# A change to a kernel

A Trainium2 kernel in Tile for eight cores. Each change is traced through the code before it is run; then its result is given, and at the end why.

## The inputs

From the reference program:

~~~python
kernel_name = 'mk_seq_preln_d1_jaxref_r4_333e51'
~~~

The reference program's inputs, by name, type and shape, before any split over the cores:

~~~text
L0_attn_u: bfloat16 [8, 1024, 256]
L0_attn_W_in: bfloat16 [2088, 256]
L0_attn_conv_w: bfloat16 [544, 1, 4]
L0_attn_conv_b: bfloat16 [544]
L0_attn_dt_bias: bfloat16 [8]
L0_attn_A_log: bfloat16 [8]
L0_attn_D_param: bfloat16 [8]
L0_attn_ln_gamma: bfloat16 [512]
L0_attn_ln_beta: bfloat16 [512]
L0_attn_W_gate: bfloat16 [512, 512]
L0_attn_b_gate: bfloat16 [512]
L0_attn_W_out: bfloat16 [256, 1024]
L0_ffn_W_fc: bfloat16 [1024, 256]
L0_ffn_ln_w: bfloat16 [1024]
L0_ffn_ln_b: bfloat16 [1024]
L0_ffn_W_proj: bfloat16 [256, 1024]
~~~

## The kernel

This version passes the check below.

~~~python
import contextlib
import concourse.bass as bass
from concourse import mybir
from concourse.kernels.custom_comms.operand import get_peer_info
from concourse.libnrt import ArmIdentity
BF = mybir.dt.bfloat16
F32 = mybir.dt.float32
ALU = mybir.AluOpType
AF = mybir.ActivationFunctionType
P = 128
T = 1024
NT = 8
D = 256
DI = 512
H = 8
N = 16
HID = 1024
PIECES = (2, 2, 1, 1, 1, 1)
def input_shard_spec():
    return {"L0_attn_u": (("core_a", "core_b", "hbm"), None, None)}
def kernel(tc, ins, outs):
    nc = tc.nc
    V, S, G, PE, SP = nc.vector, nc.scalar, nc.gpsimd, nc.tensor, nc.sync
    MM = PE.matmul
    u = ins["L0_attn_u"]
    W_in = ins["L0_attn_W_in"]
    conv_w = ins["L0_attn_conv_w"]
    conv_b = ins["L0_attn_conv_b"]
    out = outs[0]
    X = mybir.AxisListType.X
    with contextlib.ExitStack() as es:
        per = es.enter_context(tc.sbuf_pool(name="per", bufs=1))
        wk = es.enter_context(tc.sbuf_pool(name="wk", bufs=2))
        psm = es.enter_context(tc.psum_pool(name="psm", bufs=1))
        early = contextlib.ExitStack()
        pa = early.enter_context(tc.sbuf_pool(name="pa", bufs=1))
        wk3 = early.enter_context(tc.sbuf_pool(name="wk3", bufs=3))
        BANKS = {"g": 2, "x": 2, "y": 2, "s": 1, "t": 1}
        def bank(shape, dt, tag):
            return psm.tile(shape, dt, name=tag, bufs=BANKS[tag])
        def pt(name, shape, dt=BF):
            return per.tile(shape, dt, name=name)
        def pe_(name, shape, dt=BF):
            return pa.tile(shape, dt, name=name)
        def row(ap1d):
            return ap1d.unsqueeze(0).broadcast_to((P, ap1d.shape[0]))
        S.preload_act_table_set("natural_log_exp_and_others")
        U = pt("U", [P, NT, D])
        for q in range(4):
            SP.dma_start(out=U[:, q * 2:(q + 1) * 2, :], in_=u[0, q * 256:(q + 1) * 256, :].rearrange("(i p) d -> p i d", p=P))
        WbT = pe_("WbT", [P, 2, 48])
        SP.dma_start_transpose(out=WbT[:], in_=W_in[2040:2088, :])
        WxT = pe_("WxT", [P, 2, DI])
        SP.dma_start_transpose(out=WxT[:], in_=W_in[1536:2048, :])
        brow = pe_("brow", [P, 552])
        V.memset(brow[:].bitcast(F32), 0.0)
        S.dma_start(out=brow[0:1, 544:552], in_=ins["L0_attn_dt_bias"][:].unsqueeze(0))
        S.dma_start(out=brow[0:1, 0:544], in_=conv_b[:].unsqueeze(0))
        cwbc = pe_("cwbc", [P, 32, 4])
        S.dma_start(out=cwbc[:].rearrange("p c k -> p (c k)"), in_=row(conv_w[DI:DI + 32, 0, :].rearrange("c k -> (c k)")))
        alog = pt("alog", [P, H])
        S.dma_start(out=alog[:], in_=row(ins["L0_attn_A_log"][:]))
        cw = pe_("cw", [P, 4, 4])
        S.dma_start(out=cw[:], in_=conv_w[0:DI, 0, :].rearrange("(b p) k -> p b k", p=P))
        dpar = pt("dpar", [P, H])
        S.dma_start(out=dpar[:], in_=row(ins["L0_attn_D_param"][:]))
        WzT = pe_("WzT", [P, 2, 1024])
        SP.dma_start_transpose(out=WzT[:, :, DI:2 * DI], in_=W_in[DI:2 * DI, :])
        SP.dma_start_transpose(out=WzT[:, :, 0:DI], in_=W_in[0:DI, :])
        vr = pt("vr", [P, P])
        V.memset(vr[:].bitcast(F32), 0.0)
        r0 = 0
        for nm, n in (("L0_attn_ln_gamma", 4), ("L0_attn_ln_beta", 4), ("L0_attn_b_gate", 4), ("L0_ffn_ln_w", 8), ("L0_ffn_ln_b", 8)):
            SP.dma_start(out=vr[r0:r0 + n, :], in_=ins[nm][:].rearrange("(b p) -> b p", p=P))
            r0 += n
        WfT = pt("WfT", [P, 2, HID])
        SP.dma_start_transpose(out=WfT[:], in_=ins["L0_ffn_W_fc"][:, :])
        WpT = pt("WpT", [P, 8, D])
        SP.dma_start_transpose(out=WpT[:], in_=ins["L0_ffn_W_proj"][:, :])
        WgT = pt("WgT", [P, 4, DI])
        SP.dma_start_transpose(out=WgT[:], in_=ins["L0_attn_W_gate"][:, :])
        WoT = pt("WoT", [P, 8, D])
        SP.dma_start_transpose(out=WoT[:], in_=ins["L0_attn_W_out"][:, :])
        onesb = pt("onesb", [P, P])
        G.memset(onesb[:], 1.0)
        warm = bank([P, 4, P], F32, "g")
        for _ in range(20):
            MM(warm[:], onesb[:], onesb[:].unsqueeze(1).broadcast_to((P, 4, P)), start=True, stop=True)
        ident = pt("ident", [P, P])
        G.affine_select(ident[:], onesb[:], pattern=[[-1, P]], compare_op=ALU.is_equal, fill=0.0, base=0, channel_multiplier=1)
        epsb = pt("epsb", [P, 1], F32)
        G.memset(epsb[:], 1e-5)
        mhalf = pt("mhalf", [P, 4], F32)
        G.memset(mhalf[:], -0.5)
        zt = pt("zt", [P, 8])
        G.memset(zt[:].bitcast(F32), 0.0)
        onesf = pt("onesf", [P, P], F32)
        G.memset(onesf[:], 1.0)
        T80 = pe_("T80", [P, NT, 80])
        G.memset(T80[:].rearrange("p a b -> p (a b)").bitcast(F32), 0.0)
        tri = pe_("tri", [P, P], F32)
        G.affine_select(tri[:], onesf[:], pattern=[[1, P]], compare_op=ALU.is_ge, fill=0.0, base=0, channel_multiplier=-1)
        W4 = pe_("W4", [P, 2, 4, 32])
        hmask = pt("hmask", [P, H], F32)
        G.affine_select(hmask[:], onesf[:, 0:H], pattern=[[-N, H]], compare_op=ALU.is_ge, fill=0.0, base=0, channel_multiplier=1)
        G.affine_select(hmask[:], hmask[:], pattern=[[N, H]], compare_op=ALU.is_ge, fill=0.0, base=N - 1, channel_multiplier=-1)
        sel = []
        for nm, bases in (("selv", (0, 8)), ("selc", (64, 72))):
            parts = []
            for j, b0 in enumerate(bases):
                t = pt(f"{nm}{j}", [P, H], F32)
                G.affine_select(t[:], onesf[:, 0:H], pattern=[[-1, H]], compare_op=ALU.is_equal, fill=0.0, base=-b0, channel_multiplier=1)
                parts.append(t)
            G.tensor_tensor(parts[0][:], parts[0][:], parts[1][:], op=ALU.add)
            sel.append(parts[0])
        selv, selc = sel
        lsel = pt("lsel", [P, 2], F32)
        G.affine_select(lsel[:, 0:1], onesf[:, 0:1], pattern=[[0, 1]], compare_op=ALU.is_ge, fill=0.0, base=-64, channel_multiplier=1)
        G.affine_select(lsel[:, 1:2], onesf[:, 0:1], pattern=[[0, 1]], compare_op=ALU.is_ge, fill=0.0, base=15, channel_multiplier=-1)
        BC80 = pe_("BC80", [P, 2, NT, 80])
        G.memset(BC80[:].rearrange("p a b c -> p (a b c)").bitcast(F32), 0.0)
        bmask = pe_("bmask", [P, H, 64])
        G.tensor_copy(bmask[:], hmask[:].unsqueeze(2).broadcast_to((P, H, 64)))
        dI = pe_("dI", [P, H, P])
        G.tensor_tensor(dI[:], ident[:].unsqueeze(1).broadcast_to((P, H, P)), dpar[:].unsqueeze(2).broadcast_to((P, H, P)), op=ALU.mult)
        xnT = pe_("xnT", [P, 2, 3 + T])
        mv1 = pt("mv1", [P, NT, 2], F32)
        lv1 = pt("lv1", [P, NT], F32)
        rs1 = pt("rs1", [P, NT], F32)
        nm1 = pt("nm1", [P, 4], F32)
        xpT = pe_("xpT", [P, 4, 3 + T])
        mlpT = pt("mlpT", [P, 4, T])
        x0T = mlpT
        cwf = pe_("cwf", [P, 4, 4], F32)
        diag = pe_("diag", [P, 4, 4, P])
        c3 = lambda name, dt=F32: per.tile([P, NT, H], dt, name=name)
        def mkdiag(lo_, hi_):
            for j in range(lo_, hi_):
                V.tensor_scalar(diag[:, j // 4, j % 4, :], ident[:], cwf[:, j // 4, j % 4:j % 4 + 1], None, op0=ALU.mult)
        def proj(wcol, Wt, hf, tag):
            pp = bank([P, 512], F32, tag)
            for dk in range(2):
                MM(pp[:], Wt[:, dk, wcol:wcol + P], xnT[:, dk, 3 + hf * 512:3 + (hf + 1) * 512], start=(dk == 0), stop=(dk == 1))
            return pp
        def xevac(b, hf, pp):
            with tc.issue_after(lins.ins):
                S.copy(xpT[:, b, 3 + hf * 512:3 + (hf + 1) * 512], pp[:])
        man = contextlib.ExitStack()
        man.enter_context(tc.manual_schedule(engines={mybir.EngineType.DVE, mybir.EngineType.Activation}))
        V.memset(xnT[:, :, 0:3], 0.0)
        V.memset(xpT[:, :, 0:3], 0.0)
        aneg = per.tile([P, H], F32, name="aneg")
        xns = []
        def stats(i):
            st = wk.tile([P, 6], F32, name="bnst", bufs=4)
            V.bn_stats(st[:], U[:, i, :])
            return st
        def lnexp(sl_):
            S.activation(lv1[:, sl_], mv1[:, sl_, 1], AF.Ln, bias=epsb[:])
            S.activation(rs1[:, sl_], lv1[:, sl_], AF.Exp, scale=-0.5)
        def norm_act(i):
            xn = wk.tile([P, D], BF, name="xn", bufs=6)
            S.activation(xn[:], U[:, i, :], AF.Identity, scale=rs1[:, i:i + 1], bias=nm1[:, i:i + 1])
            return xn
        def norm_dve(i):
            xn = wk.tile([P, D], BF, name="xn", bufs=6)
            V.tensor_scalar(xn[:], U[:, i, :], mv1[:, i, 0:1], rs1[:, i:i + 1], op0=ALU.subtract, op1=ALU.mult)
            return xn
        sts = []
        for i in range(NT):
            sts.append(stats(i))
            if i in (1, 2, 3):
                V.bn_aggr(mv1[:, i - 1, :], sts[i - 1][:])
            if i == 3:
                V.bn_aggr(mv1[:, 3, :], sts[3][:])
                lnexp(slice(0, 4))
            if i in (5, 6):
                V.bn_aggr(mv1[:, i - 1, :], sts[i - 1][:])
            if i == 5:
                V.scalar_tensor_tensor(nm1[:], mv1[:, 0:4, 0], -1.0, rs1[:, 0:4], op0=ALU.mult, op1=ALU.mult)
                xns = [norm_act(0), norm_act(1)]
        V.bn_aggr(mv1[:, 6, :], sts[6][:])
        V.bn_aggr(mv1[:, 7, :], sts[7][:])
        lnexp(slice(4, 8))
        xns += [norm_act(2), norm_dve(3)]
        def xpose(tp, ii, xn):
            for dk in range(2):
                PE.transpose(tp[:, dk, ii * P:(ii + 1) * P], xn[:, dk * P:(dk + 1) * P], ident[:])
        tps = [bank([P, 2, 512], BF, "x") for _ in range(2)]
        for ii in range(4):
            xpose(tps[0], ii, xns[ii])
        V.tensor_copy(cwf[:], cw[:])
        for ii in range(4):
            xpose(tps[1], ii, norm_dve(4 + ii))
        S.copy(xnT[:, :, 3:515], tps[0][:])
        for dk in range(2):
            V.tensor_tensor(W4[:, dk, :, :], WbT[:, dk, 8:40].unsqueeze(1).broadcast_to((P, 4, 32)),
                            cwbc[:].rearrange("p c k -> p k c"), op=ALU.mult)
        V.tensor_copy(xnT[:, :, 515:1027], tps[1][:])
        mkdiag(0, 4)
        dtp = bank([P, NT, H], F32, "s")
        for i in range(NT):
            MM(dtp[:, i, :], onesb[:], brow[:, 544:552], start=True, stop=False)
            for dk in range(2):
                MM(dtp[:, i, :], xnT[:, dk, i * P + 3:i * P + 3 + P], WbT[:, dk, 40:48], start=False, stop=(dk == 1))
        S.activation(aneg[:], alog[:], AF.Exp)
        dtx = dtp[:]
        ab = c3("ab")
        S.activation(ab[:], dtx, AF.Abs)
        mkdiag(4, 8)
        ee = c3("ee")
        S.activation(ee[:], ab[:], AF.Exp, scale=-1.0)
        sl = c3("sl")
        S.activation(sl[:], ee[:], AF.Ln, bias=1.0)
        dt = c3("dt")
        V.scalar_tensor_tensor(dt[:], dtx, 0.0, sl[:], op0=ALU.max, op1=ALU.add)
        a = c3("a")
        V.scalar_tensor_tensor(a[:], dt[:], -1.0, aneg[:].unsqueeze(1).broadcast_to((P, NT, H)), op0=ALU.mult, op1=ALU.mult)
        dtc = c3("dtc")
        V.tensor_scalar(dtc[:], dt[:], 1e-19, None, op0=ALU.max)
        lnd = c3("lnd")
        S.activation(lnd[:], dtc[:], AF.Ln)
        mkdiag(8, 10)
        cump = bank([P, 2, NT * H], F32, "y")
        MM(cump[:, 0, :], tri[:], a[:].rearrange("p c h -> p (c h)"), start=True, stop=True)
        MM(cump[:, 1, :], onesf[:], a[:].rearrange("p c h -> p (c h)"), start=True, stop=True)
        cum = cump[:, 0, :].rearrange("p (c h) -> p c h", h=H)
        tot = cump[:, 1, :].rearrange("p (c h) -> p c h", h=H)
        wv = c3("wv")
        V.tensor_tensor(wv[:], lnd[:], cum, op=ALU.subtract)
        V.tensor_copy(T80[:, :, 0:8], cum)
        V.tensor_copy(T80[:, :, 64:72], wv[:])
        V.tensor_tensor(T80[:, :, 8:16], cum, T80[:, :, 0:8], op=ALU.subtract)
        V.tensor_tensor(T80[:, :, 72:80], wv[:], T80[:, :, 64:72], op=ALU.subtract)
        hlp = bank([80, T], BF, "t")
        for c in range(NT):
            PE.transpose(hlp[:, c * P:(c + 1) * P], T80[:, c, :], ident[:])
        we = c3("we")
        V.tensor_tensor(we[:], wv[:], tot, op=ALU.add)
        tsel = c3("tsel")
        V.tensor_tensor(tsel[:], tot, hmask[:].unsqueeze(1).broadcast_to((P, NT, H)), op=ALU.mult)
        ecum = c3("ecum", BF)
        S.activation(ecum[:], cum, AF.Exp)
        dsum = pt("dsum", [P, NT], F32)
        V.tensor_reduce(dsum[:], tsel[:], op=ALU.add, axis=X)
        HL = pe_("HL", [80, T])
        L = pe_("L", [80, T])
        for hf in range(2):
            ts = slice(hf * 512, (hf + 1) * 512)
            hins = V.tensor_copy(HL[:, ts], hlp[:, ts])
            lins = S.activation(L[:, ts], hlp[:, ts], AF.Identity, scale=lsel[0:80, 0:1], bias=lsel[0:80, 1:2])
        man.close()
        R = pe_("R", [80, H, T])
        E = pe_("E", [P, NT, H, P])
        def mkR(h, hf):
            ts = slice(hf * 512, (hf + 1) * 512)
            V.tensor_scalar(R[:, h, ts], HL[:, ts], selv[0:80, h:h + 1], selc[0:80, h:h + 1], op0=ALU.mult, op1=ALU.add)
        def epj(c, j):
            ep = bank([P, 512], F32, "yyx"[(c + j) % 3])
            MM(ep[:], L[:, c * P:(c + 1) * P], R[:, j * 4:(j + 1) * 4, c * P:(c + 1) * P], start=True, stop=True)
            S.activation(E[:, c, j * 4:(j + 1) * 4, :].rearrange("p h t -> p (h t)"), ep[:], AF.Exp)
            Ej = E[:, c, j * 4:(j + 1) * 4]
            G.affine_select(Ej, Ej, pattern=[[0, 4], [1, P]], compare_op=ALU.is_ge, fill=0.0, base=0, channel_multiplier=-1)
        def x0proj(b):
            for hf in range(2):
                pp = proj(DI + b * P, WzT, hf, "g")
                V.tensor_copy(x0T[:, b, hf * 512:(hf + 1) * 512], pp[:])
        for h in range(4):
            mkR(h, 0)
        bcp = bank([P, NT, 32], F32, "s")
        for i in range(NT):
            MM(bcp[:, i, :], onesb[:], brow[:, 512:544], start=True, stop=False)
            for k in range(4):
                for dk in range(2):
                    MM(bcp[:, i, :], xnT[:, dk, i * P + k:i * P + k + P], W4[:, dk, k, :], start=False, stop=(k == 3 and dk == 1))
        xproj = lambda b, hf: xevac(b, hf, proj(b * P, WxT, hf, "g"))
        for hf in range(2):
            xproj(0, hf)
        for c in range(4):
            epj(c, 0)
        for h in range(4, 8):
            mkR(h, 0)
        bcs = pe_("bcs", [P, NT, 32], F32)
        sg = pe_("sg", [P, NT, 32], F32)
        bins = V.tensor_copy(bcs[:], bcp[:])
        S.activation(sg[:], bcs[:], AF.Exp, scale=-1.0)
        S.activation(sg[:], sg[:], AF.Ln, bias=1.0)
        S.activation(sg[:], sg[:], AF.Exp, scale=-1.0)
        wend = c3("wend", BF)
        S.activation(wend[:], we[:], AF.Exp)
        BC = pe_("BC", [P, NT, 32])
        V.tensor_tensor(BC[:], bcs[:], sg[:], op=ALU.mult)
        for j in range(2):
            V.tensor_copy(BC80[:, j, :, 0:N], BC[:, :, j * N:(j + 1) * N])
        dec = pt("dec", [P, NT], F32)
        S.activation(dec[:], dsum[:], AF.Exp)
        for hf in range(2):
            xproj(1, hf)
        for c in range(4):
            epj(c, 1)
        for h in range(4):
            mkR(h, 1)
        with tc.issue_after(hins.ins):
            mkdiag(10, 16)
        for hf in range(2):
            xproj(2, hf)
        for c in range(4, 8):
            epj(c, 0)
        for h in range(4, 8):
            mkR(h, 1)
        for hf in range(2):
            xproj(3, hf)
        Bw = pe_("Bw", [P, NT, H, N])
        Cw = pe_("Cw", [P, NT, H, N])
        for dst, o, wgt in ((Cw, N, ecum), (Bw, 0, wend)):
            G.tensor_tensor(dst[:], BC[:, :, o:o + N].unsqueeze(2).broadcast_to((P, NT, H, N)), wgt[:].unsqueeze(3).broadcast_to((P, NT, H, N)), op=ALU.mult)
        bT = pe_("bT", [80, 2, T])
        CwT = pe_("CwT", [P, T])
        CB = pe_("CB", [P, NT, P])
        def mulM(c):
            (G if c >= 6 else V).tensor_tensor(E[:, c], E[:, c], CB[:, c, :].unsqueeze(1).broadcast_to((P, H, P)), op=ALU.mult)
        for j in range(2):
            tp = bank([80, T], BF, "t")
            for c in range(NT):
                PE.transpose(tp[:, c * P:(c + 1) * P], BC80[:, j, c, :], ident[:])
            V.tensor_copy(bT[:, j, :], tp[:])
        for c in range(4, 8):
            epj(c, 1)
        x0proj(0)
        for g in range(2):
            cbp = bank([P, 4, P], F32, "s")
            for cc in range(4):
                c = g * 4 + cc
                MM(cbp[:, cc, :], bT[:, 0, c * P:(c + 1) * P], bT[:, 1, c * P:(c + 1) * P], start=True, stop=True)
            V.tensor_copy(CB[:, g * 4:(g + 1) * 4, :], cbp[:])
        mulM(0)
        mulM(1)
        x0proj(1)
        mulM(2)
        tp = bank([P, T], BF, "t")
        for c in range(NT):
            PE.transpose(tp[:, c * P:(c + 1) * P], Cw[:, c].rearrange("p h n -> p (h n)"), ident[:])
        V.tensor_copy(CwT[:], tp[:])
        mulM(3)
        x0proj(2)
        mulM(4)
        x0proj(3)
        vp = bank([P, P], BF, "s")
        PE.transpose(vp[:], vr[:], ident[:])
        vecf = pt("vecf", [P, 28], F32)
        vins = V.tensor_copy(vecf[:], vp[:, 0:28])
        hbg = pt("hbg", [P, 4], F32)
        V.tensor_scalar(hbg[:], vecf[:, 8:12], 0.5, None, op0=ALU.mult)
        thr = pt("thr", [P, 4], F32)
        Wq = pt("Wq", [P, 8, D])
        lo = pe_("lo", [P, 1024])
        lbt = pe_("lbt", [P, 8])
        bsum = pt("bsum", [P, D], F32)
        wsm = pt("wsm", [P, D], F32)
        asum = pt("asum", [P, 4], F32)
        def absum():
            for w in range(2):
                flat = (WfT, WpT)[w][:].rearrange("p a b -> p (a b)")
                for j in range(2):
                    S.activation(lo[:], flat[:, j * 1024:(j + 1) * 1024], AF.Abs, accum_out=asum[:, 2 * w + j:2 * w + j + 1])
        def quant_thr():
            gp = bank([P, 2], F32, "t")
            av = asum[:].rearrange("p (w j) -> p w j", j=2)
            for j in range(2):
                MM(gp[:], onesf[:], av[:, :, j], start=(j == 0), stop=(j == 1))
            V.tensor_scalar(thr[:, 0:2], gp[:], 1.0 / (HID * D), 1e-6, op0=ALU.mult, op1=ALU.add)
            V.tensor_scalar(thr[:, 0:2], thr[:, 0:2], 0.5, None, op0=ALU.mult)
            V.tensor_scalar(thr[:, 2:4], thr[:, 0:2], -1.0, None, op0=ALU.mult)
        def quant_w(w):
            flat = (WfT, WpT)[w][:].rearrange("p a b -> p (a b)")
            for j in range(2):
                part = flat[:, j * 1024:(j + 1) * 1024]
                V.tensor_scalar(lo[:], part, thr[:, 2 + w:3 + w], None, op0=ALU.is_lt)
                V.tensor_scalar(part, part, thr[:, w:w + 1], None, op0=ALU.is_gt)
                V.tensor_tensor(part, part, lo[:], op=ALU.subtract)
        def quant_sums():
            V.tensor_copy(lbt[:], vecf[:, 20:28])
            for hb in range(8):
                V.tensor_scalar(Wq[:, hb, :], WpT[:, hb, :], vecf[:, 12 + hb:13 + hb], None, op0=ALU.mult)
        def quant_sums2():
            bp = bank([P, D], F32, "g")
            for hb in range(8):
                MM(bp[:], lbt[:, hb:hb + 1].broadcast_to((P, P)), WpT[:, hb, :], start=(hb == 0), stop=(hb == 7))
            S.copy(bsum[:], bp[:])
        def quant_sums3():
            wsp = bank([P, D], F32, "g")
            for hb in range(8):
                MM(wsp[:], onesb[:], Wq[:, hb, :], start=(hb == 0), stop=(hb == 7))
            S.copy(wsm[:], wsp[:])
        xs = pe_("xs", [P, NT, DI])
        ynT = pt("ynT", [P, 4, T])
        mvy = pt("mvy", [P, NT, 2], F32)
        rsy = pt("rsy", [P, NT, 3], F32)
        nmy = pt("nmy", [P, NT], F32)
        Ssts = [pe_(f"Sst{j}", [P, DI], F32) for j in range(2)]
        Sbds = [None] * NT
        sins = []
        def conv(i):
            xp = bank([P, DI], F32, "x")
            MM(xp[:], onesb[:], brow[:, 0:512], start=True, stop=False)
            for b in range(4):
                for k in range(4):
                    MM(xp[:, b * P:(b + 1) * P], xpT[:, b, i * P + k:i * P + k + P], diag[:, b, k, :], start=False, stop=(b == 3 and k == 3))
            sins.append(S.activation(xs[:, i, :], xp[:], AF.Silu))
        def state(c):
            sp = bank([P, DI], F32, "s")
            MM(sp[:], Bw[:, c].rearrange("p h n -> p (h n)"), xs[:, c, :], start=True, stop=True)
            Sst = Ssts[c % 2]
            if c == 0:
                V.tensor_copy(Sst[:], sp[:])
            else:
                V.scalar_tensor_tensor(Sst[:], Ssts[1 - c % 2][:], dec[:, c:c + 1], sp[:], op0=ALU.mult, op1=ALU.add)
            Sbds[c] = wk3.tile([P, H, 64], BF, name="Sbd", bufs=6)
            G.tensor_tensor(Sbds[c][:], Sst[:].rearrange("p (h q) -> p h q", h=H), bmask[:], op=ALU.mult)
        def zproj(b, hf):
            pz = bank([P, 512], F32, "g")
            for dk in range(2):
                MM(pz[:], WzT[:, dk, b * P:(b + 1) * P], xnT[:, dk, 3 + hf * 512:3 + (hf + 1) * 512], start=(dk == 0), stop=(dk == 1))
            zs = wk3.tile([P, 512], BF, name="zs")
            sins.append(S.activation(zs[:], pz[:], AF.Silu))
            V.tensor_tensor(mlpT[:, b, hf * 512:(hf + 1) * 512], x0T[:, b, hf * 512:(hf + 1) * 512], zs[:], op=ALU.mult)
        def yout(c):
            yp = bank([P, DI], F32, "yyyyyyxy"[c])
            if c > 0:
                MM(yp[:], CwT[:, c * P:(c + 1) * P], Sbds[c - 1][:].rearrange("p h q -> p (h q)"), start=True, stop=False)
            for h in range(H):
                sl_ = slice(h * 64, (h + 1) * 64)
                MM(yp[:, sl_], E[:, c, h, :], xs[:, c, sl_], start=(c == 0), stop=False)
                MM(yp[:, sl_], dI[:, h, :], xs[:, c, sl_], start=False, stop=(c == 0 or h == H - 1))
            st = wk.tile([P, 6], F32, name="bnst", bufs=4)
            V.bn_stats(st[:], yp[:])
            V.bn_aggr(mvy[:, c, :], st[:])
            V.tensor_scalar(rsy[:, c, 0:1], mvy[:, c, 1:2], 1e-5, None, op0=ALU.add)
            G.tensor_tensor(rsy[:, c, 1:2], rsy[:, c, 0:1], mhalf[:, 0:1], op=ALU.pow)
            V.tensor_scalar(nmy[:, c:c + 1], mvy[:, c, 0:1], -1.0, None, op0=ALU.mult)
            G.tensor_tensor(rsy[:, c, 2:3], nmy[:, c:c + 1], rsy[:, c, 1:2], op=ALU.mult)
            yn = wk.tile([P, DI], BF, name="yn")
            S.activation(yn[:], yp[:], AF.Identity, scale=rsy[:, c, 1:2], bias=rsy[:, c, 2:3])
            tp = bank([P, 4, P], BF, "t")
            for b in range(4):
                PE.transpose(tp[:, b, :], yn[:, b * P:(b + 1) * P], ident[:])
            S.copy(ynT[:, :, c * P:(c + 1) * P], tp[:])
        y2 = [pt(f"y2{hf}", [P, 4, 512]) for hf in range(2)]
        def affine(hf):
            ts = slice(hf * 512, (hf + 1) * 512)
            for b in range(4):
                V.tensor_scalar(ynT[:, b, ts], ynT[:, b, ts], vecf[:, b:b + 1], vecf[:, 4 + b:5 + b], op0=ALU.mult, op1=ALU.add)
        def gate(hf, ob):
            ts = slice(hf * 512, (hf + 1) * 512)
            gp = bank([P, 512], F32, "g")
            for kb in range(4):
                MM(gp[:], WgT[:, kb, ob * P:(ob + 1) * P], ynT[:, kb, ts], start=(kb == 0), stop=(kb == 3))
            th = wk.tile([P, 512], BF, name="th")
            S.activation(th[:], gp[:], AF.Tanh, bias=hbg[:, ob:ob + 1], scale=0.5)
            V.scalar_tensor_tensor(y2[hf][:, ob, :], th[:], 1.0, ynT[:, ob, ts], op0=ALU.add, op1=ALU.mult)
        conv(0)
        with tc.issue_after(sins[0].ins):
            absum()
        mulM(5)
        state(0)
        zproj(0, 0)
        conv(1)
        mulM(6)
        state(1)
        zproj(0, 1)
        mulM(7)
        quant_thr()
        X1 = pt("X1", [P, NT, D], F32)
        every = [pt(f"every{q}", [P, 7, n, D]) for q, n in enumerate(PIECES)]
        xn2T = pt("xn2T", [P, 2, T])
        mv2 = pt("mv2", [P, NT, 2], F32)
        rs2 = pt("rs2", [P, NT, 4], F32)
        def out_pre(g):
            op = bank([P, 2, D], F32, "sxyy"[g])
            MM(op[:], ident[:], U[:, 2 * g:2 * g + 2, :], start=True, stop=False)
            for j in range(2):
                i = 2 * g + j
                for kb in range(4):
                    MM(op[:, j, :], mlpT[:, kb, i * P:(i + 1) * P], WoT[:, kb, :], start=False, stop=False)
            return op
        def out_suf(g, op):
            gs = slice(2 * g, 2 * g + 2)
            for j in range(2):
                ii = (2 * g + j) % 4
                for kb in range(4):
                    MM(op[:, j, :], y2[g // 2][:, kb, ii * P:(ii + 1) * P], WoT[:, 4 + kb, :], start=False, stop=(j == 1 and kb == 3))
            sts = []
            for j in range(2):
                st = wk.tile([P, 6], F32, name="bnst", bufs=4)
                V.bn_stats(st[:], op[:, j, :])
                sts.append(st)
            for j in range(2):
                V.bn_aggr(mv2[:, 2 * g + j, :], sts[j][:])
            pw = V.tensor_scalar(rs2[:, gs, 0], mv2[:, gs, 1], 1e-5, None, op0=ALU.add)
            G.tensor_tensor(rs2[:, gs, 1], rs2[:, gs, 0], mhalf[:, 0:2], op=ALU.pow)
            if g >= 2:
                k = 2 * g + 1
                with tc.issue_after(pw.ins):
                    pw = V.tensor_scalar(rs2[:, k, 2:3], mv2[:, k, 0:1], -1.0, None, op0=ALU.mult)
                G.tensor_tensor(rs2[:, k, 3:4], rs2[:, k, 1:2], rs2[:, k, 2:3], op=ALU.mult)
            return pw
        def out_norm(g, op):
            xns = []
            for j in range(2):
                i = 2 * g + j
                xn = wk.tile([P, D], BF, name="xn", bufs=6)
                if g >= 2 and j == 1:
                    S.activation(xn[:], op[:, j, :], AF.Identity, scale=rs2[:, i, 1:2], bias=rs2[:, i, 3:4])
                else:
                    V.tensor_scalar(xn[:], op[:, j, :], mv2[:, i, 0:1], rs2[:, i, 1:2], op0=ALU.subtract, op1=ALU.mult)
                xns.append(xn)
            return xns
        def out_res(g, op):
            V.tensor_tensor(X1[:, 2 * g:2 * g + 2, :], op[:], bsum[:].unsqueeze(1).broadcast_to((P, 2, D)), op=ALU.add)
        def outp2(g):
            op = out_pre(g)
            pw = out_suf(g, op)
            with tc.issue_after(pw.ins):
                out_res(g, op)
            return out_norm(g, op)
        def tpose(tp, g, xns):
            for ii, xn in enumerate(xns):
                for dk in range(2):
                    PE.transpose(tp[:, dk, ii * P:(ii + 1) * P], xn[:, dk * P:(dk + 1) * P], ident[:])
            n = len(xns) * P
            S.copy(xn2T[:, :, g * 256:g * 256 + n], tp[:, :, 0:n])
        zn = [(b, hf) for b in range(1, 4) for hf in range(2)]
        for c in range(6):
            d = c + 2
            conv(d)
            if d < NT - 1:
                state(d)
            zproj(*zn[c])
            yout(c)
            if c == 3:
                quant_w(1)
            elif c == 4:
                quant_sums()
        with tc.issue_after(sins[-1].ins):
            S.preload_act_table_set("gelu_and_others")
        affine(0)
        for ob in range(4):
            gate(0, ob)
        with tc.issue_after(vins.ins):
            V.tensor_scalar(WoT[:, 4:8, :].rearrange("p a b -> p (a b)"), WoT[:, 4:8, :].rearrange("p a b -> p (a b)"), 0.5, None, op0=ALU.mult)
        yout(6)
        yout(7)
        quant_sums2()
        xa = outp2(0)
        quant_w(0)
        xa += outp2(1)
        affine(1)
        for ob in range(4):
            gate(1, ob)
        quant_sums3()
        tpose(bank([P, 2, 512], BF, "t"), 0, xa)
        early.close()
        pl = es.enter_context(tc.sbuf_pool(name="pl", bufs=1, reuse_waits="tile"))
        hTs = [pl.tile([P, 8, 512], BF, name=f"hT{hf}") for hf in range(2)]
        hT2s = [pl.tile([P, 8, 512], BF, name=f"hTq{hf}") for hf in range(2)]
        mine = [pl.tile([P, n, D], BF, name=f"mine{q}") for q, n in enumerate(PIECES)]
        fl = lambda t: t[:].rearrange("p r i d -> p r (i d)")
        m2s = [pt(f"m2{g}", [P, 5, 4], F32) for g in range(3)]
        GROUPS = ((0, 4), (4, 6), (6, 8))
        SB = "sts"
        last = []
        def fc(g, hooks={}):
            t0, t1 = GROUPS[g]
            n = (t1 - t0) * P
            hf, o = t0 // 4, (t0 % 4) * P
            per_bank = 512 // n
            hT, hT2 = hTs[hf], hT2s[hf]
            sp = bank([P, t1 - t0, 2], F32, SB[g])
            MM(sp[:].rearrange("p a b -> p (a b)"), onesb[:], zt[:, 0:2 * (t1 - t0)], start=True, stop=False)
            steps = [list(range(h, h + per_bank)) for h in range(0, 8, per_bank)]
            def stat(k):
                for hb in steps[k]:
                    for ii in range(t1 - t0):
                        for j, src in enumerate((hT, hT2)):
                            MM(sp[:, ii, j:j + 1], src[:, hb, o + ii * P:o + (ii + 1) * P], onesb[:, 0:1], start=False, stop=(hb == 7 and ii == t1 - t0 - 1 and j == 1))
            for k, hbs in enumerate(steps):
                fp = bank([P, per_bank, n], F32, "xxt"[k % 3] if g == 0 else "x")
                for jj, hb in enumerate(hbs):
                    for dk in range(2):
                        MM(fp[:, jj, :], WfT[:, dk, hb * P:(hb + 1) * P], xn2T[:, dk, t0 * P:t1 * P], start=(dk == 0), stop=(dk == 1))
                hs = slice(hbs[0], hbs[-1] + 1)
                S.activation(hT[:, hs, o:o + n], fp[:], AF.Gelu)
                (G if k == 0 and g == 0 else V).tensor_tensor(hT2[:, hs, o:o + n], hT[:, hs, o:o + n], hT[:, hs, o:o + n], op=ALU.mult)
                if k >= 2:
                    stat(k - 2)
                if k in hooks:
                    hooks[k]()
            def flush():
                stat(len(steps) - 2)
                stat(len(steps) - 1)
                return chain if g else chain()
            def chain():
                m2 = m2s[g]
                N_ = slice(0, t1 - t0)
                if True:
                    V.tensor_scalar(m2[:, 0, N_], sp[:, :, 0], -1.0 / HID, None, op0=ALU.mult)
                V.tensor_tensor(m2[:, 1, N_], m2[:, 0, N_], m2[:, 0, N_], op=ALU.mult)
                V.scalar_tensor_tensor(m2[:, 2, N_], sp[:, :, 1], 1.0 / HID, m2[:, 1, N_], op0=ALU.mult, op1=ALU.subtract)
                last[:] = [V.tensor_scalar(m2[:, 2, N_], m2[:, 2, N_], 0.0, 1e-5, op0=ALU.max, op1=ALU.add)]
                if g == 0:
                    for N2 in (slice(0, 2), slice(2, 4)):
                        G.tensor_tensor(m2[:, 3, N2], m2[:, 2, N2], mhalf[:, N2], op=ALU.pow)
                else:
                    G.tensor_tensor(m2[:, 3, N_], m2[:, 2, N_], mhalf[:, N_], op=ALU.pow)
                    G.tensor_tensor(m2[:, 4, N_], m2[:, 0, N_], m2[:, 3, N_], op=ALU.mult)
            return flush
        FT = "ggyyggyy"
        def fmain(i):
            hf, ii = divmod(i, 4)
            pp = bank([P, D], F32, FT[i])
            for hb in range(8):
                MM(pp[:], hTs[hf][:, hb, ii * P:(ii + 1) * P], Wq[:, hb, :], start=(hb == 0), stop=(hb == 7))
            return pp
        def m2of(i):
            g = 0 if i < 4 else i // 2 - 1
            return m2s[g], i - GROUPS[g][0]
        def centre(i, pp):
            m2, k = m2of(i)
            pm = pl.tile([P, D], F32, name=f"pm{i}")
            V.scalar_tensor_tensor(pm[:], wsm[:], m2[:, 0, k:k + 1], pp[:], op0=ALU.mult, op1=ALU.add)
            return pm
        def zfix(i):
            m2, k = m2of(i)
            V.scalar_tensor_tensor(X1[:, i, :], wsm[:], m2[:, 4, k:k + 1], X1[:, i, :], op0=ALU.mult, op1=ALU.add)
        def fin(i, pp):
            m2, k = m2of(i)
            q = next(q for q in range(len(PIECES)) if sum(PIECES[:q + 1]) > i)
            V.scalar_tensor_tensor(mine[q][:, i - sum(PIECES[:q]), :], pp[:], m2[:, 3, k:k + 1], X1[:, i, :], op0=ALU.mult, op1=ALU.add)
        def fproj(q):
            for i in range(sum(PIECES[:q]), sum(PIECES[:q + 1])):
                fin(i, centre(i, fmain(i)))
        by_logical = {a.logical: a for a in (ArmIdentity(k, n=128) for k in range(128))}
        def peer_of(arm):
            return get_peer_info(arm.pa, by_logical[arm.logical - arm.logical % 8].pa)
        with tc.collective(replica_groups=[list(range(8))], shared_outs=[fl(e) for e in every], sems=len(PIECES)) as cc:
            def send(q):
                for arm in tc.SwitchCoreId([mybir.EngineType.Pool], n=128):
                    r = arm.logical % 8
                    n = bin(peer_of(arm).peer_dma_mask).count("1") if r else 0
                    if r:
                        to = peer_of(arm)
                        cc.remote_dma(fl(every[q])[:, r - 1, :], mine[q][:].rearrange("p i d -> p (i d)"), remote_sem=cc.sems[q],
                                      pid=to.peer_pid, routing_id=to.peer_routing_id, dma_engine_mask=to.peer_dma_mask)
                    else:
                        if q == 0:
                            cc.wait_entry_barrier(synchronizes=[fl(every[0])])
                        got = sum(bin(peer_of(by_logical[arm.logical + k]).peer_dma_mask).count("1") for k in range(1, 8))
                        cc.wait_inc(cc.sems[q], got, acquire=[fl(every[q])])
            xb, xc = [], []
            f0 = fc(0, {3: lambda: xb.extend(outp2(2)), 5: lambda: xc.extend(outp2(3))})
            f0()
            tp = bank([P, 2, 512], BF, "t")
            tpose(tp, 2, xb)
            fproj(0)
            send(0)
            tpose(tp, 3, xc)
            fproj(1)
            send(1)
            f1 = fc(1)
            with tc.manual_schedule(engines={mybir.EngineType.DVE}):
                pm = {}
                def early4():
                    f1()()
                    pm[4] = centre(4, fmain(4))
                def send4():
                    fin(4, pm[4])
                    send(2)
                f2 = fc(2, {1: early4, 2: send4})
                chain2 = f2()
                zfix(5)
                fin(5, fmain(5))
                send(3)
                chain2()
                fin(6, centre(6, fmain(6)))
                send(4)
                zfix(7)
                fin(7, fmain(7))
                send(5)
            pid = SP.partition_id()
            with tc.If(pid == 0):
                for q, n in enumerate(PIECES):
                    for j in range(n):
                        i = sum(PIECES[:q]) + j
                        SP.dma_start(out=out[0, i * P:(i + 1) * P, :], in_=mine[q][:, j, :])
                        SP.dma_start(out=out[1:8, i * P:(i + 1) * P, :].rearrange("r p d -> p r d"), in_=every[q][:, :, j, :])
~~~

## The check

Each version is built for the chip and then run in the instruction-level simulator with its race detector on. The run must end, and the outputs must be finite and agree with the reference within bounds. A version can fail by a data race, a semaphore race, a deadlock, NaN or inf, wrong values, a read of memory that it has not written, or a refusal by the build. The simulator fills memory that was never written with NaN and refuses most reads of bytes that still belong to an earlier tile. Tile gives a tile its slot at its first write; tiles of one tag take their slots in the order in which the code first writes them, while other ready work may be reordered; a deadlock over slots is found when the kernel is built.

## Change 1, to the kernel above

~~~diff
--- before.py
+++ after.py
@@ -354,7 +354,6 @@
         thr = pt("thr", [P, 4], F32)
         Wq = pt("Wq", [P, 8, D])
         lo = pe_("lo", [P, 1024])
-        lbt = pe_("lbt", [P, 8])
         bsum = pt("bsum", [P, D], F32)
         wsm = pt("wsm", [P, D], F32)
         asum = pt("asum", [P, 4], F32)
@@ -379,19 +378,30 @@
                 V.tensor_scalar(part, part, thr[:, w:w + 1], None, op0=ALU.is_gt)
                 V.tensor_tensor(part, part, lo[:], op=ALU.subtract)
         def quant_sums():
-            V.tensor_copy(lbt[:], vecf[:, 20:28])
             for hb in range(8):
                 V.tensor_scalar(Wq[:, hb, :], WpT[:, hb, :], vecf[:, 12 + hb:13 + hb], None, op0=ALU.mult)
+        gb = T80[:, :, 0:34]
+        hl34 = HL[0:34, 0:D]
+        sel2 = pe_("sel2", [34, 2])
+        rsel = HL[0:34, D:2 * D].rearrange("p (a b) -> p a b", a=2)
+        def quant_consts():
+            G.memset(T80[:].rearrange("p a b -> p (a b)").bitcast(F32), 0.0)
+            for o in (0, 32):
+                V.tensor_copy(gb[:, :, o:o + 2], vecf[:, 12:28].rearrange("p (a b) -> p b a", a=2))
+            G.tensor_tensor(sel2[:, 0:2], ident[0:34, 0:2], ident[0:34, 32:34], op=ALU.add)
+            G.tensor_copy(rsel, sel2[:].unsqueeze(2).broadcast_to((34, 2, P)))
         def quant_sums2():
-            bp = bank([P, D], F32, "g")
+            rp_ = bank([34, D], F32, "g")
             for hb in range(8):
-                MM(bp[:], lbt[:, hb:hb + 1].broadcast_to((P, P)), WpT[:, hb, :], start=(hb == 0), stop=(hb == 7))
-            S.copy(bsum[:], bp[:])
+                MM(rp_[:], gb[:, hb, :], WpT[:, hb, :], start=(hb == 0), stop=(hb == 7))
+            V.tensor_copy(hl34, rp_[:])
+            V.tensor_tensor(hl34[32:34, :], rp_[32:34, :], hl34[32:34, :], op=ALU.subtract)
         def quant_sums3():
-            wsp = bank([P, D], F32, "g")
-            for hb in range(8):
-                MM(wsp[:], onesb[:], Wq[:, hb, :], start=(hb == 0), stop=(hb == 7))
-            S.copy(wsm[:], wsp[:])
+            sp2 = bank([P, 2, D], F32, "g")
+            for j in range(2):
+                MM(sp2[:, j, :], rsel[:, j, :], hl34, start=True, stop=True)
+            S.copy(wsm[:], sp2[:, 0, :])
+            S.copy(bsum[:], sp2[:, 1, :])
         xs = pe_("xs", [P, NT, DI])
         ynT = pt("ynT", [P, 4, T])
         mvy = pt("mvy", [P, NT, 2], F32)
@@ -540,6 +550,7 @@
             if c == 3:
                 quant_w(1)
             elif c == 4:
+                quant_consts()
                 quant_sums()
         with tc.issue_after(sins[-1].ins):
             S.preload_act_table_set("gelu_and_others")
@@ -551,13 +562,13 @@
         yout(6)
         yout(7)
         quant_sums2()
+        quant_sums3()
         xa = outp2(0)
         quant_w(0)
         xa += outp2(1)
         affine(1)
         for ob in range(4):
             gate(1, ob)
-        quant_sums3()
         tpose(bank([P, 2, 512], BF, "t"), 0, xa)
         early.close()
         pl = es.enter_context(tc.sbuf_pool(name="pl", bufs=1, reuse_waits="tile"))
~~~

### Trace

1. Hunks in order.
- `lbt` ([P, 8], pool `pa`) is dropped.
- `quant_sums` loses its `lbt` write.
- New views: `gb` over `T80`, `hl34` and `rsel` over `HL`. New tile: `sel2` [34, 2] in `pa`.
- New `quant_consts`: a Pool memset of `T80`, two DVE copies into `gb`, a Pool add into `sel2` and a Pool copy into `rsel`.
- `quant_sums2` builds `rp_` [34, 256] F32 in tag `g`, then DVE writes high and low parts into `hl34`.
- `quant_sums3` builds `sp2` [P, 2, 256] F32 in tag `g`, then two ACT copies write `wsm` and `bsum`.
- `quant_consts()` is called at c == 4, and `quant_sums3()` moves from after `gate(1, ob)` to just before `outp2(0)`.

2. Are the bytes of `T80` free by then? Its last readers are the eight `PE.transpose(hlp..., T80[:, c, :], ident[:])`. No later line of the kernel names it except the new code. The memset is traced after those reads in the same tile, so the write-after-read edge is drawn. The bitcast form matches the earlier memset of the same tile: 8·80 = 640 bf16, 320 fp32 words. The tile belongs to `pa`, which closes at `early.close()`, after `quant_sums2`.

3. Are the bytes of `HL` free? Its readers are the `mkR` calls, the last being `mkR(h, 1)` for h 4..7, all traced well before c == 4. `hl34` covers columns 0..255 and `rsel` covers 256..511, disjoint column ranges of partitions 0..33. The DVE writer of `hl34` and the Pool writer of `rsel` therefore share no byte. Each follows the old `mkR` reads through a tracked dependency on the tile. `R` already holds its own copy of what it needed.

4. Contents of `gb`. `vecf[:, 12:28].rearrange("p (a b) -> p b a", a=2)` gives b = 8, shape [P, 8, 2], with element (b, a) equal to `vecf[:, 12 + 8a + b]`. The `vr` rows are gamma 0..3, beta 4..7, b_gate 8..11, ffn ln_w 12..19, ffn ln_b 20..27. So a = 0 is ln_w and a = 1 is ln_b, block b. The output `gb[:, :, o:o + 2]` is also [P, 8, 2]. For o = 0 columns 0 and 1 are filled, for o = 32 columns 32 and 33; columns 2..31 stay at the memset zero. The values came through a bf16 `vr`, so the bf16 store loses nothing. `vecf` is written by `vins`, before the main loop.

5. `rp_` by hand. For hb = 0: lhsT `gb[:, 0, :]` is [128, 34], rhs `WpT[:, 0, :]` is [128, 256], start true. For hb = 3: neither flag. For hb = 7: stop. Row 0 becomes the sum of ln_w·Wp, row 1 the sum of ln_b·Wp, rows 32 and 33 repeat them, rows 2..31 are zero. `WpT` must be ternary already: `quant_w(1)` is called at c == 3, ahead in trace order, and `quant_w(0)` changes only `WfT`. The former `wsm` summed `Wq` = ternary times ln_w, exact in bf16, so row 0 equals it up to summation order. Output is 1 KiB per partition, inside one bank.

6. High and low split. `V.tensor_copy(hl34, rp_[:])` writes all 34 rows as bf16. Then `hl34[32:34, :] = rp_[32:34, :] - hl34[32:34, :]`. Does the in-place read see the first result? It is a same-engine read after write, which the Trainium skill's VectorE page says the DRAIN does not make safe without a semaphore; these are tile accesses, so the synchronisation is generated. Legality: one PSUM input, one SBUF input, starting partitions all 32, so no pair of SBUF inputs in different quadrants. The result is the rounding residue of the sums.

7. `sel2` and `rsel`. Pool adds `ident[0:34, 0:2]` and `ident[0:34, 32:34]`: column a has ones at row a and row 32 + a. All operands are SBUF starting at partition 0, and `ident` is complete. `sel2[:].unsqueeze(2)` broadcasts to [34, 2, 128], the shape of `rsel` (256 = 2·128). Pool cores follow each other without a barrier, yet every core reads its own partitions here, and the dependency is tracked anyway. Neither Pool instruction touches PSUM.

8. `sp2` by hand. j = 0: lhsT `rsel[:, 0, :]` [34, 128], rhs `hl34` [34, 256]. Each output partition gets row 0 + row 32, high plus low of the ln_w sum. j = 1: row 1 + row 33, the ln_b sum. The other rows multiply zero by zero, and step 4's memset leaves no stale finite junk or NaN there. The residue restores roughly 16 bits. `wsm` takes j = 0 and `bsum` j = 1, which matches `centre`/`zfix` for the column sum and `out_res` for the bias.

9. Does the second `start=True` in one bank spoil the first half? The PSUM page of the Trainium skill says that flag clears bits over the bank, not data. Group j = 0 is a single finished matmul, so nothing later accumulates on it. The tile is 2·256·4 = 2048 bytes, exactly one bank. Could ACT read half 0 while PE writes half 1? `S.copy(wsm[:], sp2[:, 0, :])` is traced after both matmuls, and same-bank pairs on two engines are serialised.

10. Moved readers. `bsum` is read first in `outp2(0)`, through `out_res`; `quant_sums3()` stands just before that call. `wsm` is first read by `centre` in `fproj(0)`, later still. Leaving `quant_sums3()` where it was would have starved `bsum`, but the last hunk moves it.

11. Slots and cycles. Tag `g` has two slots. `rp_` and `sp2` follow the four `gate(0, ob)` tiles, whose only readers are Tanh activations that need nothing later. `rp_` frees after two DVE instructions, `sp2` after two ACT copies; then `gate(1, 0)` may take one. The `sp2` matmuls wait for the DVE split, and that split needs only `rp_`, with no further PE work. The Pool writes need only `T80` transposes, `mkR` and `ident`. The `issue_after(pw.ins)` on `out_res` orders DVE only, and `bsum` arrives from ACT without needing `pw`. No loop closes.

12. Names and space. `lbt` has no remaining reader. `sel2` has its own tag in `pa` with fewer bytes per partition than `lbt`, so no growth. `Wq` is still written by `quant_sums` and still used in `fmain`.

13. Weighing. No fault was found on any traced path. The riskiest new access is `hl34` as a matmul operand with 30 idle rows; `G.memset(T80...)` with `V.tensor_copy(hl34, rp_[:])` closes it. What remains is an unseen builder check on the 34-partition shapes. The forecast is that the version passes.

Verdict before the run: it passes the check (chance of passing: 88 in 100).

### Result

The version passed the check.

## Why change 1 passed

A near version read memory that it had not written, or went out of bounds:

~~~text
concourse.bass_interp.WorkerFailure: Worker process crashed during simulation: 1 (exit code 1), 2 (exit code 1), 3 (exit code 1), 4 (exit code 1), 5 (exit code 1), 6 (exit code 1), 7 (exit code 1), 8 (exit code 1)
Worker 1 raised RuntimeError: Attempt to read data for sbuf tensor bsum_676 (id: 95) accessed memory that's uninitialized
(The other workers' errors are in this exception's `raised`, and on stderr.)
~~~

From that version to this one:

~~~diff
--- before.py
+++ after.py
@@ -563,6 +563,6 @@
         yout(7)
         quant_sums2()
+        quant_sums3()
         xa = outp2(0)
-        quant_sums3()
         quant_w(0)
         xa += outp2(1)
~~~

The easiest break is the moved writer of `bsum`. Before the change `quant_sums2()` ended with `S.copy(bsum[:], bp[:])`, ahead of `outp2(0)`. After it, `quant_sums2()` only fills `hl34`, and `bsum` is first written by `S.copy(bsum[:], sp2[:, 1, :])` inside `quant_sums3()`. Its first reader is `out_res(0, op)`, called in `xa = outp2(0)`. This version calls `quant_sums3()` before that line.

Tile draws a read-after-write edge only from a write already traced, so call order in the code decides. In the near version `quant_sums3()` stands after `xa = outp2(0)`. `out_res(0, op)` then has no earlier write to wait for, and the copy becomes a later write that follows the read. The message names the tensor, `bsum_676`, as uninitialized; it does not name the reading instruction, which is likely the `tensor_tensor` of `out_res` for group 0. The rule comes from the Tile dependency model together with this message.

The other new operands hold as well. `G.memset(T80...)` zeroes the unused columns of `gb`. `V.tensor_copy(hl34, rp_[:])` writes all 34 rows before `sp2` reads them, and `G.tensor_copy(rsel, ...)` fills the other factor.

The trace in hindsight. The forecast was right. Step 10 decided it: it found that `bsum` is read first in `outp2(0)` and that the last hunk puts `quant_sums3()` just before that call; the near version's run confirms the danger it described. Step 13 ranked `hl34` as the riskiest access, whereas the failing run concerns `bsum`, which step 10 had already closed. Step 13's remaining doubt, an unseen builder check on the 34-partition shapes, was a guess; the pass settles it for the build and the simulator. Behaviour on a chip is not run.

To carry over. When an edit moves a buffer's write from one helper into another, find the first reader in traced call order and confirm that the helper now holding the write is called before it, since Tile orders a read only after writes already traced.
